# A change to a kernel

A Trainium2 kernel in raw Bass. Each change is traced through the code before it is run; then its result is given, and at the end why.

## The inputs

From the reference program:

~~~python
kernel_name = 'mk_gps_d1_gnn_r16_7db51c'
~~~

The reference program's inputs, by name, type and shape:

~~~text
x: float32 [6250, 256]
src: int32 [100000]
dst: int32 [100000]
edge_weight: float32 [100000]
L0_gnn_weight1: float32 [64, 256]
L0_gnn_weight2: float32 [64, 256]
L0_gnn_gamma: float32 [256]
L0_gnn_beta: float32 [256]
L0_mix_w_qkv: float32 [256, 768]
L0_mix_b_qkv: float32 [768]
L0_mix_kln_g: float32 [32]
L0_mix_kln_b: float32 [32]
L0_mix_vln_g: float32 [32]
L0_mix_vln_b: float32 [32]
L0_mix_w1: float32 [256, 256]
L0_mix_b1: float32 [256]
L0_mix_w2: float32 [256, 256]
L0_mix_b2: float32 [256]
L0_ffn_Wr: float32 [256, 8]
L0_ffn_br: float32 [8]
L0_ffn_ln_g: float32 [8, 256]
L0_ffn_ln_b: float32 [8, 256]
L0_ffn_W1: float32 [8, 256, 1024]
L0_ffn_b1: float32 [8, 1024]
L0_ffn_W2: float32 [8, 1024, 256]
L0_ffn_b2: float32 [8, 256]
~~~

## The kernel

This version passes the check below. Parts that the changes do not touch are left out, as marked.

~~~python
from contextlib import ExitStack
import concourse.bass as bass
from concourse import mybir
P = 128
ALU = mybir.AluOpType
ACT = mybir.ActivationFunctionType
F32 = mybir.dt.float32
F32R = mybir.dt.float32r
BF16 = mybir.dt.bfloat16
I32 = mybir.dt.int32
U32 = mybir.dt.uint32
AX = mybir.AxisListType
# ... lines 13 to 20 left out
SLOTS = 256
class Steps:
    def __init__(self, e, sem):
        self.e, self.sem, self.n = e, sem, 0
    def done(self, instruction):
        instruction.then_inc(self.sem, 1)
        self.n += 1
    def wait(self):
        self.e.wait_ge(self.sem, self.n)
def gps_layer(nc, x, src, dst, ew, w_gnn1, w_gnn2, w_qkv, row_bkv, kv_ln, w_mix1, w_mix2, cols_mix,
              row_b2, w_router, row_br, w_up, w_down, cols_expert, row_be, out):
    N, D = x.shape
    E = src.shape[0]
    NX, _, H = w_up.shape
    NT = -(-N // P)
    NP_ = NT * P
    TAIL = N - (NT - 1) * P
    ET = -(-E // P)
    EG = -(-ET // P)
    E_TAIL = E - (ET - 1) * P
    KC = D // P
    HC = H // P
    HD = D // 8
    CH = 512
    NCH = -(-NP_ // CH)
    TRASH = NP_
    ACC_ROWS = NP_ + P
    MT = (NP_ * 2 + NX * (SLOTS - 1)) // SLOTS
    LISTS = MT * SLOTS // P
    DX = D + 4
    CT = 7
    G = NT // CT
    NQ = -(-ET // QUAD)
    Q4 = D // 4
    assert ACC_ROWS * D // P // 512 % 5 == 0
    assert ET % 2 == 0 and NT % CT == 0 and D == 2 * P and TRASH % 64 == 0 and LISTS <= P
    xn_dram = nc.dram_tensor("xn_dram", (NP_, D), F32, kind="Internal").ap()
    acc_dram = [nc.dram_tensor(f"acc{i}_dram", (ACC_ROWS, D), F32, kind="Internal").ap() for i in range(N_ACC)]
    xh_dram = nc.dram_tensor("xh_dram", (ACC_ROWS, DX), F32, kind="Internal").ap()
    sum_dram = nc.dram_tensor("sum_dram", (ACC_ROWS, D), F32, kind="Internal").ap()
    with ExitStack() as ctx:
        late = ctx.enter_context(ExitStack())
        def sem(name):
            return ctx.enter_context(nc.semaphore("s_" + name))
        def region(name, words, stack=ctx):
            t = stack.enter_context(nc.sbuf_tensor(name, [P, words], F32))
            at = [0]
            def carve(*shape, dtype=F32):
                n = 1
                for s in shape:
                    n *= s
                ap = t[:, at[0]:at[0] + n]
                at[0] += n
                assert at[0] <= words, (name, at[0], words)
                if dtype != F32:
                    ap = ap.bitcast(dtype)
                if len(shape) == 2:
                    ap = ap.rearrange("p (a b) -> p a b", a=shape[0])
                if len(shape) == 3:
                    ap = ap.rearrange("p (a b c) -> p a b c", a=shape[0], b=shape[1])
                return ap
            def again():
                at[0] = 0
            carve.again = again
            return carve
        bank = [ctx.enter_context(nc.psum_tensor(f"bank{i}", [P, 512], F32)) for i in range(8)]
        fixed = region("fixed", 4 * P + 512 + 8 * KC + 16 + 4 + 3 * P // 2)
        ident = fixed(P)
        before = fixed(P)
        after_ = fixed(P)
        zeros = fixed(512)
        cols = fixed(8, KC)
        iota8 = fixed(8)
        iota_p = fixed(P)
        missed = fixed(1)
# ... lines 96 to 98 left out
        trash_col = fixed(1)
        eps_col = fixed(1)
        ones = ctx.enter_context(nc.sbuf_tensor("ones", [P, P], F32))
        node = region("node", NT * D)
        X = node(NT, D)
        turned = region("turned", NT * D)
        xnT = turned(KC, NP_)
        small = region("small", 10 * NT + LISTS + 2 * MT)
# ... lines 107 to 110 left out
        slot_i = small(LISTS, dtype=I32)
        tex = small(MT)
        tex_i = small(MT, dtype=I32)
        third = region("third", NT * D, late)
        work = region("work", 12992, late)
# ... lines 116 to 124 left out
        S = third(S_QUADS * QUAD, P)
# ... lines 126 to 164 left out
        qT = work(KC, CH)
        ret = work(KC, CH)
        hT_mix = work(KC, CH)
# ... lines 168 to 171 left out
        s_ones, s_zeros, s_masks, s_identb = sem("ones"), sem("zeros"), sem("masks"), sem("identb")
# ... lines 173 to 175 left out
        vec = Steps(nc.vector, sem("vec"))
# ... lines 177 to 180 left out
        s_split, s_diag, s_diagp, s_base = sem("split"), sem("diag"), sem("diagp"), sem("base")
# ... lines 182 to 211 left out
        for q in range(NQ):
            due += MIX_DENSE if taken >= KV_STEPS else MIX_KV
            half, n = due / 2, 0
            while due > half and due >= 1:
# ... lines 216 to 225 left out
        def chunk(c):
            lo, hi = c * CH, min((c + 1) * CH, NP_)
# ... lines 228 to 247 left out
        def mix_tensor(e):
            yield
            def kv_add(t):
                rows = TAIL if t == NT - 1 else P
                e.wait_ge(s_kvln, 5 * t + 5)
                for g in range(2):
                    e.matmul(bank[6 + g][:, 0:P], kvn[0:rows, t % 2, g * P:(g + 1) * P],
                             kvn[0:rows, t % 2, D + g * P:D + (g + 1) * P], start=(t == 0), stop=False)
                    for i in range(2):
                        k = e.matmul(bank[6 + g][:, P + i:P + i + 1], kvn[0:rows, t % 2, i * D + g * P:i * D + (g + 1) * P],
                                     ones[0:rows, 0:1], start=False, stop=(t == NT - 1 and i == 1))
# ... lines 259 to 320 left out
        def tensor_edges(e):
            e.wait_ge(s_masks, 1)
            for t in range(NT):
# ... lines 324 to 326 left out
                for q in range(KC):
                    k = e.transpose(bank[4 + t % 4][:, q * P:(q + 1) * P], xn_ring[:, t // CT % 2, t % CT, q * P:(q + 1) * P], ident)
# ... lines 329 to 332 left out
            for use in range(6):
                rows = (src_f, raw_w, dst_f)[use // 2]
# ... lines 335 to 337 left out
                for g in range(g0, g1):
                    k = e.transpose(bank[use % 2][:, (g - g0) * P:(g - g0 + 1) * P], rows[:, g, :], ident)
# ... lines 340 to 387 left out
        def mix_vector(e):
            e.wait_ge(s_w, WEIGHTS)
            ring_waits(e)
            for row, row_b in ((bkv, bkv_b), (b2row, b2_b)):
# ... lines 392 to 395 left out
                vec.done(e.tensor_scalar(row_b, p1, ident[:, 0:1], None, ALU.mult))
# ... lines 397 to 400 left out
                vec.done(e.scalar_tensor_tensor(out=row_b, in0=p1, scalar=ident[:, 1:2], in1=row_b, op0=ALU.mult, op1=ALU.add))
                vec.done(e.tensor_tensor(r, r, p1, ALU.subtract))
                vec.wait()
                e.scalar_tensor_tensor(out=row_b, in0=r, scalar=ident[:, 2:3], in1=row_b, op0=ALU.mult, op1=ALU.add).then_inc(s_bias, 1)
                e.wait_ge(s_bias, 1 if row is bkv else 2)
# ... lines 406 to 408 left out
            for t in range(NT):
# ... lines 410 to 414 left out
                e.scalar_tensor_tensor(out=d3, in0=ksum.unsqueeze(2).broadcast_to((P, 16, HD)), scalar=-1.0 / HD, in1=g3,
                                       op0=ALU.mult, op1=ALU.add).then_inc(s_kvln, 1)
# ... lines 417 to 425 left out
                e.tensor_tensor(kvn[:, t % 2, :].rearrange("p (g d) -> p g d", d=HD), d3,
                                krs.unsqueeze(2).broadcast_to((P, 16, HD)), ALU.mult).then_inc(s_kvln, 1)
# ... lines 428 to 434 left out
            for i in range(2):
                vec.done(e.scalar_tensor_tensor(out=heads4(kvq[:, 0:P]), in0=four(kvln[:, i, 0, :]), scalar=1.0, in1=heads4(ident),
                                                op0=ALU.mult, op1=ALU.mult, accum_out=kcol[:, i:i + 1]))
                vec.wait()
            vec.done(e.memset(KV, 0.0))
            for g in range(2):
# ... lines 441 to 445 left out
                e.tensor_scalar(kvd[:, 0:P], ident, sums[:, 1:2], None, ALU.mult).then_inc(s_svd, 1)
                e.wait_ge(s_svp, g + 1)
                vec.done(e.tensor_tensor(heads4(R), heads4(bank[5][:, g * P:(g + 1) * P]), gv, ALU.mult))
                vec.wait()
                vec.done(e.scalar_tensor_tensor(out=heads4(R), in0=bv, scalar=float(N), in1=heads4(R), op0=ALU.mult, op1=ALU.add))
                vec.done(e.tensor_tensor(heads4(T), heads4(bank[6 + g][:, 0:P]), gv, ALU.mult))
                vec.wait()
                vec.done(e.scalar_tensor_tensor(out=heads4(T), in0=bv, scalar=sums[:, 0:1], in1=heads4(T), op0=ALU.mult, op1=ALU.add))
                vec.wait()
                vec.done(e.tensor_scalar(T, T, kcol[:, 0:1], None, ALU.mult))
                vec.wait()
                vec.done(e.scalar_tensor_tensor(out=T, in0=R, scalar=kcol[:, 1:2], in1=T, op0=ALU.mult, op1=ALU.add))
                vec.wait()
                for h in range(4):
                    r = slice(h * HD, (h + 1) * HD)
                    k = e.tensor_scalar(KV[r, g, r], T[r, r], 1.0 / N, None, ALU.mult)
# ... lines 462 to 487 left out
        def vector_edges(e):
            e.memset(ones[:, :], 1.0).then_inc(s_ones, 1)
            e.memset(zeros, 0.0).then_inc(s_zeros, 1)
            e.wait_ge(s_masks, 1)
            e.tensor_copy(ident_b, ident).then_inc(s_identb, 1)
# ... lines 493 to 500 left out
            for c in range(G):
# ... lines 502 to 517 left out
                for t in range(a, b):
                    e.tensor_scalar(xn_ring[:, c % 2, t - a, :], X[:, t, :], mv[:, t, 0:1], rstd[:, t:t + 1],
                                    ALU.subtract, ALU.mult).then_inc(s_xn, 1)
# ... lines 521 to 534 left out
            vec.done(e.tensor_scalar(least, least, float(NP_ - P), None, ALU.min))
            vec.wait()
            e.wait_ge(s_masks, 6)
            for h in range(2):
                e.tensor_scalar(diag[:, h, :], ident, least[:, h:h + 1], None, ALU.mult).then_inc(s_diag, 1)
# ... lines 540 to 549 left out
            e.tensor_scalar(trash_minus, src_c, -1.0, trash_col, ALU.mult, ALU.add)
# ... lines 551 to 556 left out
            vec.done(e.tensor_scalar(far, dst_rel, float(P), None, ALU.is_ge))
# ... lines 558 to 563 left out
            def select(q):
# ... lines 565 to 569 left out
                e.tensor_tensor(S[:, at:at + n, :], bank[q % 2][:, 0:n * P].rearrange("p (a b) -> p a b", a=n),
                                src_c[:, lo:lo + n].unsqueeze(2).broadcast_to((P, n, P)), ALU.is_equal).then_inc(s_select, 1)
                if q >= 2:
                    e.wait_ge(s_bt, q - 1)
                for t in tiles(q):
                    k = e.tensor_scalar(OH[:, t % (2 * QUAD), :], iota_p, dst_rel[:, t:t + 1], w_c[:, t:t + 1],
                                        ALU.is_equal, ALU.mult)
                k.then_inc(s_oh, 1)
                e.wait_ge(s_select, q + 1)
                for t in tiles(q):
                    k = e.scalar_tensor_tensor(
                        out=unread[:, t % QUAD, :], in0=S[:, t % (S_QUADS * QUAD), :], scalar=1.0, in1=after_,
                        op0=ALU.mult, op1=ALU.mult, accum_out=dup[:, t:t + 1])
                k.then_inc(s_dup, 1)
            def indices(q):
                lo, hi = tiles(q)[0], tiles(q)[-1] + 1
                e.wait_ge(s_dup, q + 1)
                vec.done(e.scalar_tensor_tensor(out=dup[:, lo:hi], in0=dup[:, lo:hi], scalar=1.0, in1=trash_minus[:, lo:hi],
                                                op0=ALU.min, op1=ALU.mult))
# ... lines 589 to 604 left out
            for i, a, b in NEGATED:
                k = e.tensor_scalar(ham_block(i, a, b), ham_block(i, a, b), -1.0, None, ALU.mult)
# ... lines 607 to 703 left out
        def iota_mask(e, ap, op, step):
            return e.affine_select(out=ap, in_=ones[:, :], compare_op=op, fill=0.0, base=0,
                                   pattern=[[step, P]], channel_multiplier=-step)
        def gpsimd_edges(e):
            e.wait_ge(s_ones, 1)
            iota_mask(e, ident, ALU.is_equal, -1).then_inc(s_masks, 1)
            iota_mask(e, before, ALU.is_gt, 1).then_inc(s_masks, 1)
            iota_mask(e, after_, ALU.is_gt, -1).then_inc(s_masks, 1)
            e.iota(trash_col, [[0, 1]], base=TRASH, channel_multiplier=1,
                   allow_small_or_imprecise_dtypes=True).then_inc(s_masks, 1)
            e.iota(iota8, [[1, 8]], base=0, channel_multiplier=0, allow_small_or_imprecise_dtypes=True).then_inc(s_masks, 1)
            e.iota(iota_p, [[1, P]], base=0, channel_multiplier=0, allow_small_or_imprecise_dtypes=True).then_inc(s_masks, 1)
# ... lines 716 to 719 left out
            for q in range(NQ):
                e.wait_ge(s_idx, q + 1)
                for t in tiles(q):
# ... lines 723 to 728 left out
                    e.indirect_dma_start(acc_dram[i], bass.IndirectOffsetOnAxis(put_i[:, t:t + 1], 0), M[:, t % (2 * QUAD), :],
                                         None, compute_op=ALU.add).then_inc(s_put[i], 16)
        def sync_edges(e):
# ... lines 732 to 737 left out
            PIECE = ACC_ROWS * D // P // 512 // 5
            def fill(n):
                i, j = n // 5, n % 5
                rows = acc_dram[i].rearrange("(p r) d -> p (r d)", p=P).rearrange("p (a b) -> p a b", b=512)
                e.dma_start(rows[:, j * PIECE:(j + 1) * PIECE, :],
                            zeros.unsqueeze(1).broadcast_to((P, PIECE, 512))).then_inc(s_acc0[i], 16)
# ... lines 744 to 752 left out
            def window(q):
# ... lines 754 to 756 left out
                e.dma_start(win[:, q % 3, :], xn_dram[bass.ds(row, P), :]).then_inc(s_win[q % 3], 16)
# ... lines 758 to 789 left out
        with nc.Block() as block:
# ... lines 791 to 811 left out
            def _(e):
                with if_missed(e):
                    e.tensor_scalar(far, dst_rel, float(P), None, ALU.is_ge).then_inc(second_table, 1)
# ... lines 815 to 818 left out
                    e.tensor_tensor(missing, w_c, far, ALU.mult).then_inc(second_table, 1)
# ... lines 820 to 827 left out
                    for t in range(ET):
# ... lines 829 to 831 left out
                        e.tensor_scalar(OH[:, t % 2, :], bank[t % 2][:, 0:P], src_c[:, t:t + 1], missing[:, t:t + 1],
                                        ALU.is_equal, ALU.mult).then_inc(second_select, 1)
# ... lines 834 to 843 left out
            def _(e):
                with if_missed(e):
                    def put_missed(t):
# ... lines 847 to 849 left out
                        e.indirect_dma_start(acc_dram[t % N_ACC], bass.IndirectOffsetOnAxis(put_i[:, t:t + 1], 0),
                                             M[:, QUAD + t % 2, :], None, compute_op=ALU.add).then_inc(added[t % N_ACC], 16)
                    e.wait_ge(second_table, 5)
                    for t in range(ET):
                        if t >= 3:
                            e.wait_ge(second_sum, t - 2)
                        e.indirect_dma_start(win[:, t % 3, :], None, xn_dram,
                                             bass.IndirectOffsetOnAxis(dst_ci[:, t:t + 1], 0)).then_inc(got[t % 3], 16)
# ... lines 858 to 867 left out
        xh2 = turned(2, CT, DX)
        W1 = turned(2, KC, H)
        W2 = turned(2, HC, D)
        work.again()
        xh = [xh2[:, 0], xh2[:, 1], work(CT, DX)]
        assert CT * DX <= KC * 5 * D
# ... lines 874 to 882 left out
        Wr = work(KC, NX)
        brow = work(NX)
        L = work(NT, NX)
        zT = work(2, KC, P)
        top = work(NT, 8)
        topi = work(NT, 8, dtype=U32)
        oh1 = work(NT, NX)
        oh2 = work(NT, NX)
        ohs = work(NT, NX)
        place = work(NT, NX)
        cnt = work(NT, NX)
        prob = work(NT, 2)
        psum_ = work(NT)
        idf = work(NT, 2)
        posf = work(NT, 2)
        pos_i = work(NT, 2, dtype=I32)
        pos_b = work(NT, 2, dtype=I32)
        pos_hi = work(NT, 2)
        pos_lo = work(NT, 2)
        token = work(NT, dtype=I32)
        token_b = work(NT, dtype=I32)
        token_hi = work(NT)
        token_lo = work(NT)
        tot = work(NX)
        toti = work(NX, dtype=I32)
        endf = work(NX)
        base = work(NX)
        tile_start = work(MT)
        tcmp = work(MT, NX)
        hot_lo = work(4, 2 * P // 2).bitcast(BF16).rearrange("p s (i n) -> p s i n", i=2)
        hot = work(4, 2 * LISTS // 2).bitcast(BF16).rearrange("p s (i n) -> p s i n", i=2)
        hot_hi = work(4, 4 * LISTS // 2).bitcast(BF16).rearrange("p s (i v n) -> p s i v n", i=2, v=2)
        iota_b = work(P // 2).bitcast(BF16)
        slot_f = work(LISTS)
        slot_t = work(LISTS)
        s_accl = [sem(f"accl{i}") for i in range(3)]
        s_accs, s_accp, s_newT, s_o1p, s_o1 = sem("accs"), sem("accp"), sem("newT"), sem("o1p"), sem("o1")
        s_bst, s_bnv, s_bnr, s_bn, s_tanh = sem("bst"), sem("bnv"), sem("bnr"), sem("bn"), sem("tanh")
        s_tok, s_brz, s_rw, s_xtra = sem("tok"), sem("brz"), sem("rw"), sem("xtra")
        s_o2p, s_x2, s_ve2, s_root2 = sem("o2p"), sem("xsum"), sem("ve2"), sem("root2")
        s_z, s_zp, s_zT, s_lg = sem("z"), sem("zp"), sem("zT"), sem("lg")
        s_L, s_sm, s_idf, s_exp = sem("L"), sem("sm"), sem("idf"), sem("exp")
        s_wgt, s_xh = sem("wgt"), sem("xh")
        s_sumd = sem("sumd")
        s_xhd = [sem(f"xhd{i}") for i in range(3)]
        s_flat, s_rank, s_tst, s_tex = sem("flat"), sem("rank"), sem("tst"), sem("tex")
        s_hot, s_hota, s_list = sem("hot"), sem("hota"), sem("list")
        s_slot = sem("slot")
        pairs = -(-NT // 2)
        def in_pair(u):
            return range(2 * u, min(2 * u + 2, NT))
        products = [[u // 2 - 1] if u % 2 == 0 and u else [] for u in range(pairs)]
        measures = [[u // 2 - 1] if u % 2 and u > 1 else [] for u in range(pairs)]
        def group(g):
            return range(g * CT, (g + 1) * CT)
        roots = [(1, 0), (1, 1)]
        for g in range(G):
            roots += [(2, g)] + ([(1, g + 2)] if g + 2 < G else [])
        def nth_root(norm, g):
            return roots.index((norm, g)) + 1
        def landed_rows(e):
            for i in range(3):
                e.wait_ge(s_xhd[i], 16 * len(range(i, G, 3)))
        def tensor_nodes(e):
            def first_product(c):
                lo, hi, w = chunk(c)
                e.wait_ge(s_newT, min(4 * c + 4, NT))
                for m in range(KC):
                    if 2 * c + m >= 4:
                        e.wait_ge(s_o1, 2 * c + m - 3)
# ... lines 953 to 957 left out
            for u in range(pairs):
                e.wait_ge(s_accs, 2 * u + 2)
                for t in in_pair(u):
                    if t >= 4:
                        e.wait_ge(s_newT, t - 3)
                    for q in range(KC):
                        at = (t % 2) * D + q * P
                        k = e.transpose(bank[t % 4][:, q * P:(q + 1) * P], accs[:, u % 3, 0, at:at + P], ident)
# ... lines 966 to 978 left out
            def turn(t):
# ... lines 980 to 982 left out
                for q in range(KC):
                    k = e.transpose(bank[(3, 6, 7)[t % 3]][:, q * P:(q + 1) * P], xh[t // CT % 3][:, t % CT, q * P:(q + 1) * P], ident)
# ... lines 985 to 1010 left out
            for t in range(NT):
# ... lines 1012 to 1014 left out
                for i in range(2):
                    k = e.matmul(bank[7][:, 0:2 * LISTS], hot_lo[:, s, i, :], hot_hi[:, s, i].rearrange("p v n -> p (v n)"),
                                 start=(t == 0 and i == 0), stop=(t == NT - 1 and i == 1))
                k.then_inc(s_list, 1)
        def vector_nodes(e):
            def measure(c):
                lo, hi = c * CH, min((c + 1) * CH, N)
# ... lines 1022 to 1045 left out
            vec.done(e.tensor_tensor(bsc, bsc, cols[:, 2, :], ALU.mult))
            vec.wait()
            vec.done(e.scalar_tensor_tensor(out=bbi, in0=bmv[:, :, 0], scalar=-1.0, in1=bsc, op0=ALU.mult, op1=ALU.mult))
# ... lines 1049 to 1054 left out
            vec.done(e.tensor_scalar(token_hi, token_b, float(-(TRASH // 64)), None, ALU.add))
# ... lines 1056 to 1072 left out
            def first_norm(g):
# ... lines 1074 to 1076 left out
                for t in group(g):
                    e.tensor_scalar(xh[g % 3][:, t - g * CT, 0:D], X[:, t, :], mv[:, t, 0:1], rstd[:, t:t + 1],
                                    ALU.subtract, ALU.mult).then_inc(s_z, 1)
            def second_norm(g):
                norm_inverse(2, g)
                e.wait_ge(s_zp, CT * (g + 1))
                for t in group(g):
                    k = e.tensor_scalar(xh[g % 3][:, t - g * CT, 0:D], xh[g % 3][:, t - g * CT, 0:D], mv[:, t, 0:1],
                                        rstd[:, t:t + 1], ALU.subtract, ALU.mult)
# ... lines 1086 to 1102 left out
            def weigh(g):
# ... lines 1104 to 1109 left out
                vec.done(e.tensor_tensor(prob[:, a:b], prob[:, a:b], psum_[:, a:b].unsqueeze(2).broadcast_to((P, CT, 2)),
                                              ALU.mult))
# ... lines 1112 to 1116 left out
                e.tensor_tensor(xh[g % 3][:, :, D:D + 2], prob[:, a:b], psum_[:, a:b].unsqueeze(2).broadcast_to((P, CT, 2)),
                                ALU.mult).then_inc(s_wgt, 1)
# ... lines 1119 to 1152 left out
            for i, oh in enumerate((oh1, oh2)):
                vec.done(e.tensor_tensor(oh, iota8.unsqueeze(1).broadcast_to((P, NT, NX)),
                                         idf[:, :, i:i + 1].broadcast_to((P, NT, NX)), ALU.is_equal))
# ... lines 1156 to 1161 left out
            for x_ in range(NX):
                vec.done(e.tensor_tensor_scan(place[:, :, x_], ones[:, 0:NT], cnt[:, :, x_], 0.0, ALU.mult, ALU.add))
            vec.wait()
            vec.done(e.tensor_scalar(toti, place[:, NT - 1, :], float(SLOTS - 1), None, ALU.add))
            vec.wait()
            vec.done(e.tensor_scalar(toti, toti, SLOTS.bit_length() - 1, None, ALU.logical_shift_right))
            vec.wait()
            vec.done(e.tensor_scalar(tot, toti, float(SLOTS), None, ALU.mult))
            vec.wait()
            vec.done(e.tensor_tensor_scan(endf, ones[:, 0:NX], tot, 0.0, ALU.mult, ALU.add))
            vec.wait()
            e.wait_ge(s_tst, 1)
            vec.done(e.tensor_tensor(tcmp, tile_start.unsqueeze(2).broadcast_to((P, MT, NX)),
                                     endf.unsqueeze(1).broadcast_to((P, MT, NX)), ALU.is_ge))
            vec.wait()
            vec.done(e.tensor_reduce(tex, tcmp, AX.X, ALU.add))
            vec.wait()
            vec.done(e.tensor_scalar(tex, tex, float(NX - 1), None, ALU.min))
            vec.wait()
            e.tensor_copy(tex_i, tex).then_inc(s_tex, 1)
            vec.done(e.tensor_tensor(base, endf, tot, ALU.subtract))
            vec.done(e.tensor_tensor(place, place, cnt, ALU.subtract))
            vec.wait()
            vec.done(e.tensor_tensor(place, place, bank[1][:, 0:NT * NX].rearrange("p (a b) -> p a b", b=NX), ALU.add))
            vec.wait()
            vec.done(e.tensor_tensor(place, place, base.unsqueeze(1).broadcast_to((P, NT, NX)), ALU.add))
            for i, oh in enumerate((oh1, oh2)):
                vec.wait()
                vec.done(e.tensor_tensor(ohs, oh, place, ALU.mult))
                vec.wait()
                vec.done(e.tensor_reduce(posf[:, :, i], ohs, AX.X, ALU.add))
            vec.wait()
            vec.done(e.tensor_copy(pos_i, posf))
            vec.wait()
            vec.done(e.tensor_scalar(pos_b, pos_i, 7, None, ALU.logical_shift_right))
            vec.wait()
            vec.done(e.tensor_copy(pos_hi, pos_b))
            vec.wait()
            vec.done(e.tensor_scalar(pos_b, pos_i, P - 1, None, ALU.bitwise_and))
            vec.wait()
            vec.done(e.tensor_copy(pos_lo, pos_b))
            vec.wait()
            for t in range(NT):
                s = t % 4
                if t >= 4:
                    e.wait_ge(s_list, t - 3)
                e.tensor_tensor(hot[:, s], iota_b[:, 0:LISTS].unsqueeze(1).broadcast_to((P, 2, LISTS)),
                                pos_hi[:, t, :].unsqueeze(2).broadcast_to((P, 2, LISTS)), ALU.is_equal).then_inc(s_hot, 1)
                e.tensor_tensor(hot_lo[:, s], iota_b.unsqueeze(1).broadcast_to((P, 2, P)),
                                pos_lo[:, t, :].unsqueeze(2).broadcast_to((P, 2, P)), ALU.is_equal).then_inc(s_hot, 1)
            e.wait_ge(s_list, NT)
            vec.done(e.tensor_scalar(slot_f, bank[7][:, 0:LISTS], 64.0, float(TRASH), ALU.mult, ALU.add))
            vec.wait()
            vec.done(e.tensor_tensor(slot_f, slot_f, bank[7][:, LISTS:2 * LISTS], ALU.add))
            vec.wait()
            vec.done(e.tensor_scalar(slot_t, slot_f, float(TRASH), trash_col, ALU.is_equal, ALU.mult))
            vec.wait()
            e.tensor_tensor(slot_i, slot_f, slot_t, ALU.max).then_inc(s_slot, 1)
        def scalar_nodes(e):
            def first_evict(c):
                lo, hi, w = chunk(c)
                for m in range(KC):
                    e.wait_ge(s_o1p, KC * c + m + 1)
                    e.activation(out1T[:, m, lo:hi], bank[4 + (2 * c + m) % 4][:, 0:w], ACT.Copy).then_inc(s_o1, 1)
            evicted = 0
            for u in range(pairs):
                for t in in_pair(u):
                    e.wait_ge(s_accp, t + 1)
                    e.activation(newT[:, :, t * P:(t + 1) * P], bank[t % 4][:, 0:2 * P].rearrange("p (k n) -> p k n", k=KC),
                                 ACT.Copy).then_inc(s_newT, 1)
                for c in products[u]:
                    first_evict(c)
                    evicted += 1
            for c in range(evicted, NCH):
                first_evict(c)
            e.wait_ge(s_bnv, 1)
            e.activation(bsc, bsc, ACT.Sqrt).then_inc(s_bnr, 1)
            e.dma_start(xh_dram[TRASH:TRASH + P, :], zeros[:, 0:DX]).then_inc(s_xtra, 16)
            e.dma_start(sum_dram[TRASH:TRASH + P, :], zeros[:, 0:D]).then_inc(s_xtra, 16)
            e.wait_ge(s_bn, 1)
            for c in range(NCH):
                lo, hi, w = chunk(c)
                for m in range(KC):
                    k = e.activation(out1T[:, m, lo:hi], out1T[:, m, lo:hi], ACT.Tanh, bias=bbi[:, m:m + 1], scale=bsc[:, m:m + 1])
                k.then_inc(s_tanh, 1)
            def norm_root(norm, g):
                a, b = g * CT, (g + 1) * CT
                e.wait_ge(s_ve2, nth_root(norm, g))
                e.activation(ve[:, a:b], ve[:, a:b], ACT.Sqrt).then_inc(s_root2, 1)
            norm_root(1, 0)
            norm_root(1, 1)
            for g in range(G):
                a, b = g * CT, (g + 1) * CT
                for t in group(g):
                    e.wait_ge(s_zp, t + 1)
                    if t >= 2:
                        e.wait_ge(s_lg, t - 1)
                    e.activation(zT[:, t % 2], bank[(3, 6, 7)[t % 3]][:, 0:2 * P].rearrange("p (k n) -> p k n", k=KC),
                                 ACT.Copy).then_inc(s_zT, 1)
                norm_root(2, g)
                if g + 2 < G:
                    norm_root(1, g + 2)
                e.wait_ge(s_sm, 2 * g + 2)
                e.activation(L[:, a:b], L[:, a:b], ACT.Exp)
                e.activation(prob[:, a:b], prob[:, a:b], ACT.Exp).then_inc(s_exp, 1)
            for t in range(NT):
                s = t % 4
                e.wait_ge(s_hot, 2 * t + 1)
                if t >= 4:
                    e.wait_ge(s_list, t - 3)
                for v, part in enumerate((token_hi, token_lo)):
                    k = e.activation(hot_hi[:, s, :, v, :], hot[:, s], ACT.Copy, scale=part[:, t:t + 1])
                k.then_inc(s_hota, 1)
        def gpsimd_nodes(e):
            e.wait_ge(s_bn, 1)
            e.iota(token, [[P, NT]], base=0, channel_multiplier=1).then_inc(s_tok, 1)
            e.iota(tile_start, [[SLOTS, MT]], base=0, channel_multiplier=0,
                   allow_small_or_imprecise_dtypes=True).then_inc(s_tst, 1)
        def sync_nodes(e):
            e.wait_ge(s_mfin, NT)
            e.wait_ge(s_mh, KC * NCH)
            e.wait_ge(s_mfp, NT)
            e.wait_ge(s_mha, KC * NCH)
            e.wait_ge(s_ham, 1)
            for u in range(pairs):
                n = len(in_pair(u))
                if u >= 3:
                    e.wait_ge(s_accp, in_pair(u - 3)[-1] + 1)
                for i in range(N_ACC):
                    e.dma_start(accs[:, u % 3, i, 0:n * D].rearrange("p (t d) -> p t d", d=D),
                                acc_dram[i][2 * u * P:(2 * u + n) * P, :].rearrange("(t p) d -> p t d", p=P)).then_inc(s_accl[u % 3], 16)
            e.wait_ge(s_brz, 1)
            e.dma_start(brow[0:1, :], row_br.rearrange("(a n) -> a n", a=1)).then_inc(s_rw, 16)
            e.dma_start(Wr, w_router.rearrange("(k p) n -> p k n", p=P)).then_inc(s_rw, 16)
            def summed(g):
                e.wait_ge(s_x2, CT * (g + 1))
                e.dma_start(sum_dram[g * CT * P:(g + 1) * CT * P, :].rearrange("(t p) d -> p t d", p=P),
                            X[:, g * CT:(g + 1) * CT, :]).then_inc(s_sumd, 16)
            def normed(g):
                e.wait_ge(s_wgt, g + 1)
                e.wait_ge(s_xh, g + 1)
                e.wait_ge(s_idf, g + 1)
                e.dma_start(xh_dram[g * CT * P:(g + 1) * CT * P, :].rearrange("(t p) d -> p t d", p=P),
                            xh[g % 3]).then_inc(s_xhd[g % 3], 16)
            summed(0)
            summed(1)
            for g in range(G):
                if g + 2 < G:
                    summed(g + 2)
                if g:
                    normed(g - 1)
            normed(G - 1)
        tensor_nodes(nc.tensor)
        vector_nodes(nc.vector)
        scalar_nodes(nc.scalar)
        gpsimd_nodes(nc.gpsimd)
        sync_nodes(nc.sync)
        late.close()
        up = ctx.enter_context(nc.sbuf_tensor("up_parts", [P, 4 * KC * H + 2 * 2 * KC * SLOTS], F32R))
        down = ctx.enter_context(nc.sbuf_tensor("down_parts", [P, 4 * HC * D + 2 * HC * SLOTS], F32R))
        def parts(tensor, at, n, a, b):
            return tensor[:, at:at + n * a * b].rearrange("p (n a b) -> p n a b", n=n, a=a)
        W1s = parts(up, 0, 4, KC, H)
        xTs = parts(up, 4 * KC * H, 4, KC, SLOTS)
# ... lines 1326 to 1332 stand in the diff
        hf = node(2, 2 * SLOTS)
        yb = node(2, 2, D)
        wsel = node(2, 4)
# ... lines 1336 to 1368 stand in the diff
                    ps = bank[1 + (h // 2) % 4][:, (h % 2) * SLOTS:(h % 2 + 1) * SLOTS]
                    for q in range(KC):
                        for wp, xp in TERMS:
                            k = e.matmul(ps, W1s[:, 2 * b + wp, q, h * P:(h + 1) * P], xTs[:, 2 * b + xp, q, :],
                                         start=(q == 0 and (wp, xp) == TERMS[0]), stop=(q == KC - 1 and (wp, xp) == TERMS[-1]))
# ... lines 1374 to 1380 stand in the diff
                    if h % 2 == 0:
                        e.wait_ge(s_hl, 4 * i + h // 2 + 1)
                    for c in range(2):
                        for hp, wp in TERMS:
                            k = e.matmul(bank[5 + c][:, 0:D], hTs[:, hp, h, c * P:(c + 1) * P], W2s[:, 2 * b + wp, h, :],
                                         start=(h == 0 and hp == 0 and wp == 0), stop=(h == HC - 1 and hp == 1))
# ... lines 1387 to 1393 stand in the diff
                b = i % 2
                e.wait_ge(s_xf, i + 1)
                if i >= 2:
                    e.wait_ge(s_l1, HC * (i - 1))
                vec.done(e.tensor_copy(xTs[:, 2 * b], xf))
# ... lines 1399 to 1420 stand in the diff
                for j in range(4):
                    two = hTs[:, :, 2 * j:2 * j + 2, :].rearrange("p n a b -> p n (a b)")
                    e.wait_ge(s_hh, 4 * i + j + 1)
# ... lines 1424 to 1434 stand in the diff
                    e.wait_ge(s_ec[i % 3], 32 * (i // 3 + 1))
                    if i >= 2:
                        e.wait_ge(s_add, 16 * (2 * i - 4 + c + 1))
                    vec.done(e.tensor_tensor(yb[:, b, c, :], bank[5 + c][:, 0:D], erow[:, i % 3, :], ALU.add))
                    vec.wait()
                    e.wait_ge(s_ws, i + 1)
                    e.tensor_scalar(yb[:, b, c, :], yb[:, b, c, :], wsel[:, b, 2 * c:2 * c + 1], None, ALU.mult).then_inc(s_y, 1)
# ... lines 1442 to 1448 stand in the diff
                e.wait_ge(s_xeT, i + 1)
                e.wait_ge(s_ec[i % 3], 32 * (i // 3 + 1))
                if i:
                    e.wait_ge(s_xl, i)
                for q in range(KC):
                    k = e.activation(xf[:, q, :], bank[0][:, q * SLOTS:(q + 1) * SLOTS], ACT.Identity,
                                     bias=ecol[:, i % 3, KC + q:KC + q + 1], scale=ecol[:, i % 3, q:q + 1])
                k.then_inc(s_xf, 1)
            e.wait_ge(s_o2p, NT)
            high(0, W1, W1s, s_w1, s_w1h)
            rows_in(0)
            e.wait_ge(s_slot, 1)
            landed_rows(e)
            high(0, W2, W2s, s_w2, s_w2h)
            high(1, W1, W1s, s_w1, s_w1h)
            for i in range(MT):
                for j in range(4):
                    e.wait_ge(s_l1, HC * i + 2 * j + 2)
                    if 4 * i + j >= 2:
                        e.wait_ge(s_hl, 4 * i + j - 1)
                    for u in (2 * j, 2 * j + 1):
                        e.activation(hf[:, j % 2, (u % 2) * SLOTS:(u % 2 + 1) * SLOTS],
                                     bank[1 + j % 4][:, (u % 2) * SLOTS:(u % 2 + 1) * SLOTS], ACT.Gelu,
                                     bias=ecol[:, i % 3, 2 * KC + u:2 * KC + u + 1]).then_inc(s_g, 1)
                    e.wait_ge(s_g, HC * i + 2 * j + 2)
                    if i:
                        e.wait_ge(s_l2, i)
                    e.activation(hTs[:, 0, 2 * j:2 * j + 2, :].rearrange("p a b -> p (a b)"), hf[:, j % 2, :],
                                 ACT.Copy).then_inc(s_hh, 1)
                if i + 1 < MT:
                    rows_in(i + 1)
                    high(i + 1, W2, W2s, s_w2, s_w2h)
                if i + 2 < MT:
                    e.wait_ge(s_l1, HC * (i + 1))
# ... lines 1483 to 1517 stand in the diff
                e.dma_start(W1[:, b], w_up[bass.ds(x_, 1), :, :].rearrange("a (k p) n -> p (a k) n", p=P)).then_inc(s_w1[b], 16)
                e.dma_start(ecol[:, i % 3, :], cols_expert[bass.ds(x_, 1), :, :].rearrange("a p n -> (a p) n")).then_inc(s_ec[i % 3], 16)
                e.dma_start(erow[:, i % 3, :], row_be[bass.ds(x_, 1), :].broadcast_to((P, D))).then_inc(s_ec[i % 3], 16)
                e.dma_start(W2[:, b], w_down[bass.ds(x_, 1), :, :].rearrange("a (k p) n -> p (a k) n", p=P)).then_inc(s_w2[b], 16)
            e.wait_ge(s_tex, 1)
            e.wait_ge(s_sumd, 16 * G)
            e.wait_ge(s_z, NT)
            landed_rows(e)
            for i in range(MT):
                load(i)
            e.wait_ge(s_add, 16 * 2 * MT)
            copy_out(e, (0, 2))
            e.wait_ge(s_out, 16 * 4)
        def copy_out(e, pieces):
            step = N * D // 4
            for i in pieces:
                o_, s_ = (a.rearrange("n d -> (n d)")[i * step:(i + 1) * step].rearrange("(a b) -> a b", a=80) for a in (out, sum_dram))
                e.dma_start(o_, s_).then_inc(s_out, 16)
        tensor_experts(nc.tensor)
        vector_experts(nc.vector)
        scalar_experts(nc.scalar)
        gpsimd_experts(nc.gpsimd)
        sync_experts(nc.sync)
        nc.scalar.wait_ge(s_add, 16 * 2 * MT)
        copy_out(nc.scalar, (1, 3))
        nc.scalar.wait_ge(s_out, 16 * 4)
def kernel(x, src, dst, edge_weight, L0_gnn_weight1, L0_gnn_weight2, L0_gnn_gamma, L0_gnn_beta, L0_mix_w_qkv,
           L0_mix_b_qkv, L0_mix_kln_g, L0_mix_kln_b, L0_mix_vln_g, L0_mix_vln_b, L0_mix_w1, L0_mix_b1, L0_mix_w2,
           L0_mix_b2, L0_ffn_Wr, L0_ffn_br, L0_ffn_ln_g, L0_ffn_ln_b, L0_ffn_W1, L0_ffn_b1, L0_ffn_W2, L0_ffn_b2):
    import numpy as np
    import concourse.bacc as bacc
    from concourse.bass_utils import run_bass_kernel_spmd
    D, heads = 256, 8
# ... lines 1551 to 1554 left out
    NX = L0_ffn_W1.shape[0]
# ... lines 1556 to 1569 left out
    args = [nc.dram_tensor(n, a.shape, mybir.dt.from_np(a.dtype), kind="ExternalInput").ap() for n, a in arrays.items()]
    out = nc.dram_tensor("out", tuple(x.shape), F32, kind="ExternalOutput").ap()
# ... lines 1572 to 1574 left out
~~~

## The check

Each version is built for the chip and then run in the instruction-level simulator with its race detector on. The run must end, and the outputs must be finite and agree with the reference within bounds. A version can fail by a data race, a semaphore race, a deadlock, NaN or inf, wrong values, a read of memory that it has not written, or a refusal by the build. The simulator fills memory that was never written with NaN and refuses most reads of bytes that still belong to an earlier tile.

## Change 1, to the kernel above

~~~diff
--- before.py
+++ after.py
@@ -1326,7 +1326,7 @@
         W2s = parts(down, 0, 4, HC, D)
         hTs = parts(down, 4 * HC * D, 2, HC, SLOTS)
         node.again()
-        xe = node(2, 2, DX)
+        xe = node(3, 2, DX)
         ecol = node(3, 2 * KC + HC)
         erow = node(3, D)
         xf = node(KC, SLOTS)
@@ -1336,33 +1336,34 @@
         s_w1 = [sem(f"w1{i}") for i in range(2)]
         s_w2 = [sem(f"w2{i}") for i in range(2)]
         s_ec = [sem(f"ec{i}") for i in range(3)]
-        s_xe = [sem(f"xe{i}") for i in range(2)]
+        s_xe = [sem(f"xe{i}") for i in range(3)]
         s_w1h, s_w2h, s_w1l, s_w2l = sem("w1h"), sem("w2h"), sem("w1l"), sem("w2l")
         s_xeT, s_xf, s_xl, s_wr, s_ws = sem("xeT"), sem("xf"), sem("xl"), sem("wr"), sem("ws")
         s_l1, s_g, s_hh, s_hl, s_l2 = sem("l1"), sem("g"), sem("hh"), sem("hl"), sem("l2")
         s_y, s_add, s_out = sem("y"), sem("add"), sem("out")
         TERMS = ((0, 0), (0, 1), (1, 0))
-        def flat_part(Ws, i, half, j=None):
+        WIDE = 1024
+        WIDES = KC * H // WIDE
+        def flat_part(Ws, i, half, j):
             w = Ws[:, 2 * (i % 2) + half].rearrange("p a b -> p (a b)")
-            return w if j is None else w[:, j * CH:(j + 1) * CH]
+            return w[:, j * WIDE:(j + 1) * WIDE]
         def flat_raw(W, i, j):
-            return W[:, i % 2].rearrange("p a b -> p (a b)")[:, j * CH:(j + 1) * CH]
+            return W[:, i % 2].rearrange("p a b -> p (a b)")[:, j * WIDE:(j + 1) * WIDE]
         def tensor_experts(e):
             def rows_in(i):
-                b = i % 2
-                e.wait_ge(s_xe[b], 32 * (i // 2 + 1))
+                e.wait_ge(s_xe[i % 3], 32 * (i // 3 + 1))
                 if i:
                     e.wait_ge(s_xf, i)
                 for q in range(KC):
                     for c in range(2):
-                        k = e.transpose(bank[0][:, q * SLOTS + c * P:q * SLOTS + (c + 1) * P], xe[:, b, c, q * P:(q + 1) * P], ident)
+                        k = e.transpose(bank[0][:, q * SLOTS + c * P:q * SLOTS + (c + 1) * P], xe[:, i % 3, c, q * P:(q + 1) * P], ident)
                 k.then_inc(s_xeT, 1)
             e.wait_ge(s_slot, 1)
             rows_in(0)
             for i in range(MT):
                 b = i % 2
                 e.wait_ge(s_xl, i + 1)
-                e.wait_ge(s_w1l, 4 * (i + 1))
+                e.wait_ge(s_w1l, WIDES * (i + 1))
                 for h in range(HC):
                     if i and h % 2 == 0:
                         e.wait_ge(s_g, HC * (i - 1) + h + 2)
@@ -1374,7 +1375,7 @@
                     k.then_inc(s_l1, 1)
                 if i + 1 < MT:
                     rows_in(i + 1)
-                e.wait_ge(s_w2l, 4 * (i + 1))
+                e.wait_ge(s_w2l, WIDES * (i + 1))
                 if i:
                     e.wait_ge(s_y, 2 * i)
                 for h in range(HC):
@@ -1387,7 +1388,7 @@
                 k.then_inc(s_l2, 1)
         def vector_experts(e):
             def low(i, W, Ws, high, done, j):
-                e.wait_ge(high, 4 * (i + 1))
+                e.wait_ge(high, WIDES * (i + 1))
                 e.tensor_tensor(flat_part(Ws, i, 1, j), flat_raw(W, i, j), flat_part(Ws, i, 0, j).bitcast(F32),
                                 ALU.subtract).then_inc(done, 1)
             def rows_in(i):
@@ -1399,22 +1400,22 @@
                 vec.wait()
                 e.tensor_tensor(xTs[:, 2 * b + 1], xf, xTs[:, 2 * b].bitcast(F32), ALU.subtract).then_inc(s_xl, 1)
                 ws = wsel[:, b, :].rearrange("p (c n) -> p c n", n=2)
-                e.wait_ge(s_xe[b], 32 * (i // 2 + 1))
+                e.wait_ge(s_xe[i % 3], 32 * (i // 3 + 1))
                 if i >= 2:
                     e.wait_ge(s_y, 2 * (i - 1))
-                e.tensor_scalar(ws, xe[:, b, :, D + 2:D + 4], tex[:, i:i + 1], None, ALU.is_equal).then_inc(s_wr, 1)
+                e.tensor_scalar(ws, xe[:, i % 3, :, D + 2:D + 4], tex[:, i:i + 1], None, ALU.is_equal).then_inc(s_wr, 1)
                 e.wait_ge(s_wr, 2 * i + 1)
-                e.tensor_tensor(ws, ws, xe[:, b, :, D:D + 2], ALU.mult).then_inc(s_wr, 1)
+                e.tensor_tensor(ws, ws, xe[:, i % 3, :, D:D + 2], ALU.mult).then_inc(s_wr, 1)
                 e.wait_ge(s_wr, 2 * i + 2)
                 e.tensor_tensor(wsel[:, b, 0:4:2], wsel[:, b, 0:4:2], wsel[:, b, 1:4:2], ALU.add).then_inc(s_ws, 1)
             e.wait_ge(s_o2p, NT)
             e.wait_ge(s_slot, 1)
             landed_rows(e)
             e.wait_ge(s_exp, G)
-            for j in range(4):
+            for j in range(WIDES):
                 low(0, W1, W1s, s_w1h, s_w1l, j)
             rows_in(0)
-            for j in range(4):
+            for j in range(WIDES):
                 low(0, W2, W2s, s_w2h, s_w2l, j)
             for i in range(MT):
                 b = i % 2
@@ -1424,11 +1425,11 @@
                     if i:
                         e.wait_ge(s_l2, i)
                     e.tensor_tensor(two[:, 1], hf[:, j % 2, :], two[:, 0].bitcast(F32), ALU.subtract).then_inc(s_hl, 1)
-                    if i + 1 < MT:
-                        low(i + 1, W1, W1s, s_w1h, s_w1l, j)
+                    if i + 1 < MT and j % 2:
+                        low(i + 1, W1, W1s, s_w1h, s_w1l, j // 2)
                 if i + 1 < MT:
                     rows_in(i + 1)
-                    for j in range(4):
+                    for j in range(WIDES):
                         low(i + 1, W2, W2s, s_w2h, s_w2l, j)
                 for c in range(2):
                     e.wait_ge(s_l2, i + 1)
@@ -1442,7 +1443,7 @@
         def scalar_experts(e):
             def high(i, W, Ws, loaded, done):
                 e.wait_ge(loaded[i % 2], 16 * (i // 2 + 1))
-                for j in range(4):
+                for j in range(WIDES):
                     k = e.activation(flat_part(Ws, i, 0, j), flat_raw(W, i, j), ACT.Copy)
                     k.then_inc(done, 1)
             def rows_in(i):
@@ -1483,35 +1484,35 @@
                     high(i + 2, W1, W1s, s_w1, s_w1h)
         def gpsimd_experts(e):
             def gather(i):
-                if i >= 2:
-                    e.wait_ge(s_xeT, i - 1)
-                    e.wait_ge(s_wr, 2 * (i - 1))
+                if i >= 3:
+                    e.wait_ge(s_xeT, i - 2)
+                    e.wait_ge(s_wr, 2 * (i - 2))
                 for c in range(2):
-                    e.indirect_dma_start(xe[:, i % 2, c, :], None, xh_dram,
-                                         bass.IndirectOffsetOnAxis(slot_i[:, 2 * i + c:2 * i + c + 1], 0)).then_inc(s_xe[i % 2], 16)
+                    e.indirect_dma_start(xe[:, i % 3, c, :], None, xh_dram,
+                                         bass.IndirectOffsetOnAxis(slot_i[:, 2 * i + c:2 * i + c + 1], 0)).then_inc(s_xe[i % 3], 16)
             e.wait_ge(s_slot, 1)
             e.wait_ge(s_xtra, 32)
             landed_rows(e)
             e.wait_ge(s_sumd, 16 * G)
             e.wait_ge(s_z, NT)
-            gather(0)
-            gather(1)
+            for i in range(3):
+                gather(i)
             for i in range(MT):
-                if i + 2 < MT:
+                if 3 <= i + 2 < MT:
                     gather(i + 2)
                 for c in range(2):
                     n = 2 * i + c
                     e.wait_ge(s_y, n + 1)
-                    if n:
-                        e.wait_ge(s_add, 16 * n)
+                    if i and c == 0:
+                        e.wait_ge(s_add, 16 * 2 * i)
                     e.indirect_dma_start(sum_dram, bass.IndirectOffsetOnAxis(slot_i[:, n:n + 1], 0), yb[:, i % 2, c, :], None,
                                          compute_op=ALU.add).then_inc(s_add, 16)
         def sync_experts(e):
             def load(i):
                 b = i % 2
                 if i >= 2:
-                    e.wait_ge(s_w1l, 4 * (i - 1))
-                    e.wait_ge(s_w2l, 4 * (i - 1))
+                    e.wait_ge(s_w1l, WIDES * (i - 1))
+                    e.wait_ge(s_w2l, WIDES * (i - 1))
                 if i >= 3:
                     e.wait_ge(s_y, 2 * (i - 2))
                 x_ = e.value_load(tex_i[0:1, i:i + 1], min_val=0, max_val=NX - 1)
~~~

### Trace

1. The diff in order.
- `xe = node(3, 2, DX)`: one more slot in the node region. Every later carve shifts by 520 words.
- `s_xe`: three semaphores instead of two.
- `WIDE = 1024`, `WIDES = KC * H // WIDE`: the `flat_part` and `flat_raw` slices get wider.
- Tensor `rows_in`: slot `i % 3`. The `s_w1l` and `s_w2l` waits use `WIDES`.
- Vector `low`, `rows_in` and prologue: `WIDES` pieces and `xe` slot `i % 3`. Inside the j loop, `low` for W1 runs only for odd j, with `j // 2`.
- Scalar `high`: `WIDES` pieces.
- Pool `gather`: three slots, waits moved by one, three gathers up front, loop condition `3 <= i + 2 < MT`.
- Pool scatter-add: the wait on `s_add` before every n becomes one wait per tile, at c == 0.
- Sync `load`: counts scaled by `WIDES`.

2. Sizes. `hTs` is taken in pairs for j in 0..3, and `HC * i + 2 * j + 2` ends at HC, so HC = 8 and H = 1024. With D = 256 and KC = 2, KC*H = 2048 and HC*D = 2048. WIDES = 2 and pieces 0:1024 and 1024:2048 cover both W1 and W2 exactly. Each operand is a one-dimensional SBUF run. The fp32 view, float32r target and ACT.Copy are as before, only longer.

3. Space in node. The asserts ask for NT % 7 == 0 and (NT+1)/2 a multiple of 5, with LISTS at most 128. NT = 49 fits these, giving 12544 words. The carves are xe 1560, ecol 36, erow 768, xf 512, hf 1024, yb 1024, wsel 8, together 4932 words. They fit.

4. Can the shifted carves touch X while it is still live? Sync and Pool both wait `s_sumd` at `16 * G` (all DMA reads of X) and `s_z` at NT (first-norm reads) before their first load or gather. The scalar write of `xf` follows `s_xeT`, which follows the gather. These waits cover all of X and not an offset, so the shift closes.

5. Weight counts. `high` gives 2 increments per tile and `low` waits `WIDES * (i + 1)` = 2(i+1). For tile 0, both `low` calls run after 2. In the loop, j = 1 calls piece 0 and j = 3 calls piece 1, so `s_w1l` rises by 2 per tile and reaches 4 after tile 0. Tensor at i = 1 waits 4. Load(2) waits `s_w1l` >= 2 and `s_w2l` >= 2, meaning tile 0 is fully split. `high(i + 2, W1...)` overwrites the high half of tile i after `s_l1 >= HC * (i + 1)`, and raw W1 for i+2 arrives only after `s_w1l` counts tile i. Delaying `low` to odd j adds no cycle: its input `high(i+1)` was issued one iteration earlier on ScalarE, behind `s_l1 >= HC * i`.

6. Gather ring. Up front gathers 0, 1 and 2 fill slots 0, 1 and 2. Loop i = 0 gives i+2 = 2, skipped. i = 1 runs gather(3) into slot 0 with `s_xeT >= 1` and `s_wr >= 2`. Tensor rows_in(0) gives `s_xeT` = 1. Vector rows_in(0) gives `s_wr` = 2, whose second increment is the last read of `xe[:, 0]`. Middle trip: gather(10) into slot 1 waits 8 and 16, meaning tile 7 is consumed. 7 % 3 = 1, correct. The last gather is MT-1 at i = MT-3.

7. Can the gather semaphores mix uses? Each use brings 32 and both waiters ask for 32*(i//3+1). Gather(i+3) follows both consumers' increments for tile i, and each consumer passed its `s_xe` wait first. No intermediate value is ever waited for, so this closes. Gather(3) also cannot deadlock: at Pool i = 1 it needs only rows_in(0).

8. Scatter-add issue order. Before, n = 1 waited `s_add >= 16`, so at most one of these DMAs was in flight. Now:
- i = 0: n = 0 waits `s_y >= 1` and is issued. n = 1 waits `s_y >= 2` and is issued with no wait on n = 0.
- i = 1: n = 2 waits `s_add >= 32`, then n = 3 is issued without waiting for n = 2.
- i = 2: n = 4 waits 64, and n = 5 follows freely.
So both halves of a tile can be in flight on one semaphore.

9. Do the two halves write the same rows of `sum_dram`? Within one tile all real tokens belong to one expert and top-2 names an expert once, so real rows differ. Empty slots do not: `slot_t` puts `trash_col` = TRASH + p in column 2i and in column 2i+1 alike. A partly filled tile with more than 128 empty slots has both DMAs accumulate into row TRASH+p. The Trainium skill's DMA page says an accumulate reads and later writes with nothing held between, and that one DMA must wait for the earlier one's semaphore. That is a DRAM conflict, though it may add only zeros, and by real rows it needs a sparse tile. A checker that takes the whole `sum_dram` as the footprint would meet it at n = 1.

10. Who else waits on `s_add`? Vector, for i >= 2: `e.wait_ge(s_add, 16 * (2 * i - 4 + c + 1))`. At i = 2, c = 0 that is 16, before it overwrites `yb[:, 0, 0, :]`, the source of scatter n = 0. DMAs 0 and 1 both increment `s_add` and can both be in flight. The value 16 can be made of parts of each, or of DMA 1 alone. At c = 1 the wait is 32, which is unambiguous. At i = 3, c = 0 it is 48, with DMAs 2 and 3 mixed in the same way.

11. Does another path order Vector behind DMA 0? Pool waits `s_add >= 32` only before n = 2. Vector rows_in(3), run at i = 2, waits for gather(3). Gather(3) is issued at the top of Pool i = 1, before that 32 wait. `s_l2`, `s_ec[2]` and `s_ws` do not pass through n = 2 either: load(2) waits no `s_y`. Gather(4) comes at Pool i = 2, and Vector consumes it in rows_in(4), a later iteration. No path through Pool's 32 wait orders it.

12. Does sharing the Pool queue help? The Trainium skill's DMA page states that DMAs on one queue are not ordered in completion, and that two in-flight DMAs sharing a semaphore make an intermediate threshold unsound.

13. The final waits for 32*MT on Sync and Scalar are full totals and close.

14. Weighing. Ring, weight pieces and space hold. Removing the wait inside a tile likely leaves Vector's odd-multiple waits on `s_add` open to increments of either DMA, from tile 2 on any data. The overlap of trash rows is the second fault and could be named first by a coarse footprint. The forecast is a semaphore race on `s_add`, with a data race on `sum_dram` the main alternative.

Verdict before the run: it fails with a semaphore race (chance of passing: 20 in 100).

### Result

The version failed with a data race.

~~~text
RaceCondition: Single-core race (core 0)
READ(sum_dram) without proper synchronization with prior op WRITE(sum_dram) that updates s_add to 336, but this READ only waited on s_add >= 320. Both are SDMA packets (numbered per (queue, engine) ring, over the whole run, in the order their producers registered them): prior is packet #828 on SWDGE queue 0 (qPoolDynamic) engine 2; current is packet #829 on SWDGE queue 0 (qPoolDynamic) engine 2: same ring (engine 2), but no packet from #828 up to (not including) #829 carries DMB, and a bit on the later packet itself orders nothing before it. Remedy: DMB on the earlier packet (or one between th [cut]
Prior Instruction I-51916 :  PL DMACopy out=[dt.float32@sum_dram_set:[[256, 6400], [1, 256]]] in=[dt.float32@node_set+3900:[[12544, 128], [1, 256]], dt.int32@small_set+510:[[714, 128], [1, 1]], R[Pool_last_index_51914]] queue=qPoolDynamic mode=Copy oob_is_err=True cce_op=AluOpType.add single_packet=False ant_dge_precooked=False  update:S[s_add]+=16
Current Instruction I-51920 :  PL DMACopy out=[dt.float32@sum_dram_set:[[256, 6400], [1, 256]]] in=[dt.float32@node_set+4156:[[12544, 128], [1, 256]], dt.int32@small_set+511:[[714, 128], [1, 1]], R[Pool_last_index_51918]] queue=qPoolDynamic mode=Copy oob_is_err=True cce_op=AluOpType.add single_packet=False ant_dge_precooked=False  update:S[s_add]+=16
~~~

## Trying a fix

Step 9 found it: I-51916 is n = 20 (336 = 16 * 21) and I-51920 is n = 21, tile 10's halves; n = 21's read has only 320, tile 9's total. `if i and c == 0:` set it off; a wait before every n also cures step 10.

~~~diff
--- before.py
+++ after.py
@@ -1504,6 +1504,6 @@
                     n = 2 * i + c
                     e.wait_ge(s_y, n + 1)
-                    if i and c == 0:
-                        e.wait_ge(s_add, 16 * 2 * i)
+                    if n:
+                        e.wait_ge(s_add, 16 * n)
                     e.indirect_dma_start(sum_dram, bass.IndirectOffsetOnAxis(slot_i[:, n:n + 1], 0), yb[:, i % 2, c, :], None,
                                          compute_op=ALU.add).then_inc(s_add, 16)
~~~

Each scatter-add now waits for the full count of all earlier ones, so its read of `sum_dram` follows n - 1's write and Vector's odd multiples of 16 become unambiguous. Pool waits only on its own earlier DMAs, so no cycle arises. The gather ring and the wider weight pieces stay. The remaining risk is a fault in those parts after tile 10, but their counts repeat per tile and steps 5 to 7 hold, so a pass is likely. Chance of passing: 92 in 100.

The patched version passed the check.

The run confirms the pair of scatters as the fault; the patched version was not run on a chip. The patch cures it and gives up the overlap of a tile's halves, while the ring and `WIDE` pieces stay. No run tested Vector's odd counts alone. "Pool waits only on its own earlier DMAs" is false: `e.wait_ge(s_y, n + 1)` remains; only the restored wait is of that kind.

## Why change 1 failed

The Trainium skill's DMA page gives the deciding rule: a shared queue does not order a later DMA's read after an earlier DMA's write. Before the change, `16 * n` ahead of each n > 0 supplied that order.

On a chip the reported pair looks harmless: trash rows of `xh_dram` are zeroed, so their weights are zero, and `copy_out` reads N rows. Real rows differ between the halves.

The trace in hindsight. Step 14 ranked wrongly: it put "a semaphore race on `s_add`" first, "from tile 2 on any data". The failing run got to tile 10's scatters without such a report. Step 9 held the reported cause, and its condition, more than 128 empty slots, fits the report. That tile 10's halves meet in trash rows is inferred from the code: the message prints no row numbers, and the lines that set `idf` are left out. Its coarse-footprint case, a report at n = 1, did not apply: the report came at n = 21.

Step 10's ambiguity is supported by the code only at the last tile: an increment that a wait did not count is safe if it is ordered after the wait or after the increments counted, and there the other half's is neither; before that, Vector's `rows_in(i + 1)` has already waited for gather(i + 1), issued on the same Pool queue after both scatters of tile i - 2. That the checker would flag it is not shown by any run. Its "or of DMA 1 alone" goes too far if both DMAs use the same 16 engines, since an engine's increment lands only after its earlier writes; a mix of the two suffices. The patched version has no such mix, because each scatter-add after the first is issued after the full count of those before it.

To carry over. When a wait between two DMAs is removed, compute the rows that each reads or writes, padding entries included, and look for a row that both touch and at least one writes. Then check separately every wait for an intermediate count on their common semaphore.
